# A change to a kernel

A Trainium2 kernel in raw Bass. Each change is traced through the code before it is run; then its result is given, and at the end why.

## The inputs

From the reference program:

~~~python
kernel_name = 'mk_adaln_d1_jaxref_r8_7c14a1'
~~~

The reference program's inputs, by name, type and shape:

~~~text
L0_attn_x: float32 [8, 512, 128]
L0_attn_A: float32 [64, 64]
L0_attn_Bw: float32 [64, 128]
L0_attn_Bb: float32 [64]
L0_attn_Cw: float32 [128, 64]
L0_attn_Cb: float32 [128]
L0_attn_Dw: float32 [128, 128]
L0_attn_Db: float32 [128]
L0_attn_W_ih: float32 [384, 128]
L0_attn_b_ih: float32 [384]
L0_attn_W_hh: float32 [384, 128]
L0_attn_b_hh: float32 [384]
L0_attn_proj_w: float32 [128, 128]
L0_attn_proj_b: float32 [128]
L0_attn_gate_w: float32 [2, 128]
L0_attn_gate_b: float32 [2]
L0_ffn_gate_w: float32 [8, 128]
L0_ffn_w1: float32 [8, 128, 512]
L0_ffn_b1: float32 [8, 512]
L0_ffn_w2: float32 [8, 512, 128]
L0_ffn_b2: float32 [8, 128]
L0_c: float32 [8, 128]
L0_wmod: float32 [128, 768]
~~~

## The kernel

This version passes the check below.

~~~python
import concourse.bass as bass
from concourse import mybir
from contextlib import ExitStack
F32 = mybir.dt.float32
BF16 = mybir.dt.bfloat16
ALU = mybir.AluOpType
ACT = mybir.ActivationFunctionType
AX = mybir.AxisListType
P = 128
B = 8
T = 16
NT = 32
SSM = 64
E = 8
FC = 4
EPS = 1e-5
ZS_COLS = 2 * B
BANK = 512
WIDE = 96
KB = 3
W_HH, W_IH, W_B, W_DG = 0, 3 * P, 6 * P, 7 * P
W_PROJ = W_DG + P + 2
W_ROUTE = W_PROJ + P
W_MOD = W_ROUTE + E
W_ALL = W_MOD + 6 * P
BI_ALL = 2 * P + 2
CB_N, CB_IH, CB_HH = 0, 2, 5
CB_ALL = 8
C_ID, C_SCORE = 0, P
C_ALL = C_SCORE + E
Y_S, Y_G, Y_R = 0, P, P + 2
FFN0 = 10
SEED_STEPS = 6
BIAS_STEPS = 9
LOOP_FIRST, LOOP_TURNS = 4, 13
def adaln_kernel(nc, x, silu_in, weights, ssm_weights, w1, b1, w2, b2, col_bias, bias_a, bias_b,
                 bias_const, const, out):
    ctx = ExitStack()
    with ctx:
        def sb(name, shape, dt=F32):
            return ctx.enter_context(nc.sbuf_tensor(name, shape, dt))
        def bank(name):
            return ctx.enter_context(nc.psum_tensor(name, [P, 512], F32))
        def sem(name):
            return ctx.enter_context(nc.semaphore(name))
        x_sb = sb("x_sb", [P, NT * P])
        w_sb = sb("w_sb", [P, W_ALL])
        ws_sb = sb("ws_sb", [P, 2 * P])
        w1_sb = sb("w1_sb", [P, E * FC * P])
        w2_sb = sb("w2_sb", [P, E * FC * P])
        b1_sb = sb("b1_sb", [P, E * FC])
        b2_sb = sb("b2_sb", [P, E * P])
        cb_sb = sb("cb_sb", [P, CB_ALL])
        gate_bias = sb("gate_bias", [P, 3])
        r_seed = sb("r_seed", [P, P])
        n_seed = sb("n_seed", [P, 2 * P])
        zs_seed = sb("zs_seed", [P, T * ZS_COLS])
        const_sb = sb("const_sb", [P, C_ALL])
        ba_sb = sb("ba_sb", [KB, BI_ALL])
        bb_sb = sb("bb_sb", [KB, BI_ALL])
        bc_sb = sb("bc_sb", [KB, KB])
        part_f = sb("part_f", [KB, BI_ALL])
        part_b = sb("part_b", [KB, BI_ALL], BF16)
        bias_bf = sb("bias_bf", [KB, BI_ALL], BF16)
        ones_bf = sb("ones_bf", [KB, P], BF16)
        ct_sb = sb("ct_sb", [P, B])
        ct_sig = sb("ct_sig", [P, B])
        ct_tok = sb("ct_tok", [P, P])
        mod = sb("mod", [P, 6 * P])
        mod_a = sb("mod_a", [P, 2 * P])
        mod_s = sb("mod_s", [P, 2 * P])
        h_hist = sb("h_hist", [P, 2, P])
        h_scan = sb("h_scan", [P, 2, 3 * WIDE])
        zeros = sb("zeros", [P, P])
        s_hist = sb("s_hist", [P, 2, P])
        r_fac = sb("r_fac", [P, 2, B, 2])
        z_fac = sb("z_fac", [P, 2, 2, B, 3])
        nhn = sb("nhn", [P, 2, B, 3])
        eps = sb("eps", [P, 1])
        half = sb("half", [P, 1])
        st1 = sb("st1", [P, 6])
        ve1 = sb("ve1", [P, 1])
        ve2 = sb("ve2", [P, 1])
        mv1 = sb("mv1", [P, 2])
        rs1 = sb("rs1", [P, 1])
        xn1 = sb("xn1", [P, P])
        xc1 = sb("xc1", [P, P])
        h1 = sb("h1", [P, P])
        h1T = sb("h1T", [P, 2, P])
        g_sb = sb("g_sb", [P, 2])
        yr_sb = sb("yr_sb", [P, P])
        mix = sb("mix", [P, P])
        mixg = sb("mixg", [P, P])
        x1_sb = sb("x1_sb", [P, 2, P])
        st2 = sb("st2", [P, 6])
        mv2 = sb("mv2", [P, 2])
        rs2 = sb("rs2", [P, 1])
        xn2 = sb("xn2", [P, P])
        xc2 = sb("xc2", [P, P])
        h2 = sb("h2", [P, P])
        h2T = sb("h2T", [P, 2, P])
        lmax = sb("lmax", [P, 1])
        ld = sb("ld", [P, E])
        sp = sb("sp", [P, E])
        sn = sb("sn", [P, E])
        rn = sb("rn", [P, E])
        ex = sb("ex", [P, E])
        esum = sb("esum", [P, 1])
        prob = sb("prob", [P, 1])
        score = sb("score", [P, E])
        top = sb("top", [P, 1])
        sel = sb("sel", [P, 2, E])
        hid_a = sb("hid_a", [P, 2, P])
        hid_b = sb("hid_b", [P, 2, P])
        acc = sb("acc", [P, 2, P])
        accg = sb("accg", [P, P])
        o_sb = sb("o_sb", [P, 2, P])
        nr_bank = [bank("nr_bank0"), bank("nr_bank1")]
        zs_bank = bank("zs_bank")
        hid_bank = [bank("hid_bank_a"), bank("hid_bank_b")]
        y_bank = [bank("y_bank0"), bank("y_bank1")]
        work = bank("work")
        c_loaded, s_loaded, m_loaded = sem("c_loaded"), sem("s_loaded"), sem("m_loaded")
        x0_loaded, w_loaded, x_loaded = sem("x0_loaded"), sem("w_loaded"), sem("x_loaded")
        w1_loaded, w2_loaded = sem("w1_loaded"), sem("w2_loaded")
        bias_loaded, b_loaded = sem("bias_loaded"), sem("b_loaded")
        bias_step, ones_set = sem("bias_step"), sem("ones_set")
        ct_sig_done, ct_done, ct_ready = sem("ct_sig_done"), sem("ct_done"), sem("ct_ready")
        mod_filled, mod_copied, mod_step, mod_ready = (
            sem("mod_filled"), sem("mod_copied"), sem("mod_step"), sem("mod_ready"))
        state_zeroed, half_set, hist_ready = sem("state_zeroed"), sem("half_set"), sem("hist_ready")
        r_ready, z_ready, hn_ready = sem("r_ready"), sem("z_ready"), sem("hn_ready")
        sigr_ready, sig_ready = sem("sigr_ready"), sem("sig_ready")
        r_seeded, n_seeded, zs_seeded, seed_step = sem("r_seeded"), sem("n_seeded"), sem("zs_seeded"), sem("seed_step")
        pre_n_ready, hs_ready, tanh_ready, h_ready = (
            sem("pre_n_ready"), sem("hs_ready"), sem("tanh_ready"), sem("h_ready"))
        ve1_done, ve2_done, rs1_ready, rs2_ready = sem("ve1_done"), sem("ve2_done"), sem("rs1_ready"), sem("rs2_ready")
        ln1_step, ln1_ready, h1_step, h1_ready = sem("ln1_step"), sem("ln1_ready"), sem("h1_step"), sem("h1_ready")
        h1T_filled, h1T_ready = sem("h1T_filled"), sem("h1T_ready")
        y_filled, gates_ready, yr_ready, mix_ready = (
            sem("y_filled"), sem("gates_ready"), sem("yr_ready"), sem("mix_ready"))
        mixg_done, x1_ready, ln2_step, ln2_ready = sem("mixg_done"), sem("x1_ready"), sem("ln2_step"), sem("ln2_ready")
        h2_step, h2_ready, h2T_filled, h2T_ready = sem("h2_step"), sem("h2_ready"), sem("h2T_filled"), sem("h2T_ready")
        logits_filled, lmax_done, ld_ready, sp_ready = (
            sem("logits_filled"), sem("lmax_done"), sem("ld_ready"), sem("sp_ready"))
        route_step, prob_done, sel_ready = sem("route_step"), sem("prob_done"), sem("sel_ready")
        y_seeded, w1a_ready, w1b_ready, relu_a_ready, relu_b_ready = (
            sem("y_seeded"),
            sem("w1a_ready"), sem("w1b_ready"), sem("relu_a_ready"), sem("relu_b_ready"))
        w2_done, acc_done, accg_done, o_ready, stored = (
            sem("w2_done"), sem("acc_done"), sem("accg_done"), sem("o_ready"),
            [sem("stored0"), sem("stored1")])
        def ge(eng, s, n):
            if not isinstance(n, int) or n > 0:
                eng.wait_ge(s, n)
        def exists(tile):
            return not isinstance(tile, int) or 0 <= tile < NT
        def slots(eng, slot):
            for c in range(LOOP_FIRST):
                slot(c, c % 2, c // 2)
            with eng.Fori(0, LOOP_TURNS) as i:
                for q in range(2):
                    slot(i * 2 + (LOOP_FIRST + q), q, i + LOOP_FIRST // 2)
            for c in range(LOOP_FIRST + 2 * LOOP_TURNS, NT + 2):
                slot(c, c % 2, c // 2)
        def ffn_steps(c, q, t, lag):
            n = t - FFN0 - lag
            back = 0
            while n < 0:
                n += T
                back += 1
            return c - 1 - back, (q + 1 + back) % 2, n
        def tail(c, t):
            return isinstance(c, int) and c >= NT and (c, t) != (NT, 0)
        def hidden(block_b, c, t, s):
            banks = nr_bank if tail(c, t) and s % 2 else hid_bank
            return banks[block_b][:, 0:P]
        def prev(q, t):
            return (q, (t - 1) * B) if t else (1 - q, (T - 1) * B)
        def r_cols(q, t, width=B):
            return nr_bank[1 - q][:, 2 * P + t * B:2 * P + t * B + width]
        def n_pairs(q, t, width=B):
            return nr_bank[q][:, 2 * t * B:2 * (t * B + width)].rearrange("p (b k) -> p b k", k=2)
        def h_now(k, width=B):
            return h_scan[:, k, 0:3 * width].rearrange("p (b m) -> p b m", m=3)[:, :, 2]
        def z_cols(q, t, width=B):
            at = (q * T + t) * ZS_COLS
            return slice(at, min(at + width, BANK))
        def s_cols(q, t):
            at = (q * T + t) * ZS_COLS + B
            return slice(at, at + B)
        def zs_half(q):
            return zs_bank[:, q * T * ZS_COLS:(q + 1) * T * ZS_COLS]
        mod_sa, mod_ca, mod_ga, mod_sb, mod_cb, mod_gb = (mod[:, k * P:(k + 1) * P] for k in range(6))
        ident = const_sb[:, C_ID:C_ID + P]
        ones_tok = ones_bf[:, :]
        block = ctx.enter_context(nc.Block())
        @block.sync
        def _(eng):
            eng.dma_start(ct_sb[:, :], silu_in[:, :]).then_inc(c_loaded, 16)
            eng.dma_start(x_sb[:, 0:2 * P], x[:, 0:2 * P]).then_inc(x0_loaded, 16)
            eng.dma_start(cb_sb[:, :], col_bias[:, :]).then_inc(s_loaded, 16)
            eng.dma_start(const_sb[:, :], const[:, :]).then_inc(s_loaded, 16)
            eng.dma_start(w_sb[:, 0:W_MOD], weights[:, 0:W_MOD]).then_inc(w_loaded, 16)
            eng.dma_start(ws_sb[:, :], ssm_weights[:, :]).then_inc(w_loaded, 16)
            eng.dma_start(ba_sb[:, :], bias_a[:, :]).then_inc(bias_loaded, 16)
            eng.dma_start(bb_sb[:, :], bias_b[:, :]).then_inc(bias_loaded, 16)
            eng.dma_start(bc_sb[:, :], bias_const[:, :]).then_inc(bias_loaded, 16)
            eng.dma_start(x_sb[:, 2 * P:], x[:, 2 * P:]).then_inc(x_loaded, 16)
            eng.dma_start(b1_sb[:, :], b1[:, :]).then_inc(b_loaded, 16)
            eng.dma_start(b2_sb[:, :], b2[:, :]).then_inc(b_loaded, 16)
            eng.dma_start(w1_sb[:, :], w1[:, :]).then_inc(w1_loaded, 16)
            eng.dma_start(w2_sb[:, :], w2[:, :]).then_inc(w2_loaded, 16)
            def slot(c, q, pair):
                j = c - 2
                if exists(j):
                    ge(eng, o_ready, j + 1)
                    if isinstance(j, int):
                        dst = out[:, j * P:(j + 1) * P]
                    else:
                        dst = out[:, bass.ds(j * P, P)]
                    eng.dma_start(dst, o_sb[:, q, :]).then_inc(stored[q], 16)
            slots(eng, slot)
            for q in range(2):
                eng.wait_ge(stored[q], 16 * NT // 2)
        @block.gpsimd
        def _(eng):
            eng.memset(h_scan[:, :, :], 0.0).then_inc(state_zeroed, 1)
            eng.memset(nhn[:, :, :, :], 0.0).then_inc(state_zeroed, 1)
            eng.memset(r_fac[:, :, :, 0], 0.0).then_inc(state_zeroed, 1)
            eng.memset(z_fac[:, :, 0, :, 0], 0.0).then_inc(state_zeroed, 1)
            eng.memset(z_fac[:, :, 0, :, 1], -1.0).then_inc(state_zeroed, 1)
            eng.memset(s_hist[:, :, :], 0.0).then_inc(state_zeroed, 1)
            eng.memset(zeros[:, :], 0.0).then_inc(half_set, 1)
            eng.memset(half[:, :], -0.5).then_inc(half_set, 1)
            eng.memset(eps[:, :], EPS).then_inc(half_set, 1)
            eng.wait_ge(half_set, 3)
            def rstd(j, mv, ve, rs, step, ve_done, rs_ready):
                ge(eng, step, 2 * j + 2)
                nc.gpsimd.tensor_tensor(ve[:, :], mv[:, 1:2], eps[:, :], ALU.add).then_inc(ve_done, 1)
                ge(eng, ve_done, j + 1)
                nc.gpsimd.tensor_tensor(rs[:, :], ve[:, :], half[:, :], ALU.pow).then_inc(rs_ready, 1)
            def pre_rstd(j):
                rstd(j, mv1, ve1, rs1, ln1_step, ve1_done, rs1_ready)
            def pre_modulate(j):
                ge(eng, ln1_ready, j + 1)
                ge(eng, h1T_filled, j)
                nc.gpsimd.tensor_tensor(xc1[:, :], xn1[:, :], mod_ca, ALU.mult).then_inc(h1_step, 1)
                ge(eng, h1_step, j + 1)
                nc.gpsimd.tensor_tensor(h1[:, :], xc1[:, :], mod_sa, ALU.add).then_inc(h1_ready, 1)
            def slot(c, q, pair):
                if exists(c + 1):
                    pre_rstd(c + 1)
                j = c - 1
                if exists(j):
                    ge(eng, mix_ready, j + 1)
                    nc.gpsimd.tensor_tensor(mixg[:, :], mix[:, :], mod_ga, ALU.mult).then_inc(mixg_done, 1)
                    ge(eng, mixg_done, j + 1)
                    xs = x_sb[:, j * P:(j + 1) * P] if isinstance(j, int) else x_sb[:, bass.ds(j * P, P)]
                    nc.gpsimd.tensor_tensor(x1_sb[:, 1 - q, :], mixg[:, :], xs, ALU.add).then_inc(x1_ready, 1)
                if exists(c + 1):
                    pre_modulate(c + 1)
                if exists(j):
                    rstd(j, mv2, ve2, rs2, ln2_step, ve2_done, rs2_ready)
                    ge(eng, ln2_ready, j + 1)
                    nc.gpsimd.tensor_tensor(xc2[:, :], xn2[:, :], mod_cb, ALU.mult).then_inc(h2_step, 1)
                    ge(eng, h2_step, j + 1)
                    nc.gpsimd.tensor_tensor(h2[:, :], xc2[:, :], mod_sb, ALU.add).then_inc(h2_ready, 1)
                j = c - 2
                if exists(j):
                    ge(eng, acc_done, E * (j + 1))
                    ge(eng, o_ready, j)
                    nc.gpsimd.tensor_tensor(accg[:, :], acc[:, q, :], mod_gb, ALU.mult).then_inc(accg_done, 1)
                    ge(eng, accg_done, j + 1)
                    ge(eng, stored[q], pair * 16 - 16)
                    nc.gpsimd.tensor_tensor(o_sb[:, q, :], accg[:, :], x1_sb[:, q, :], ALU.add).then_inc(o_ready, 1)
            pre_rstd(0)
            eng.wait_ge(mod_step, 1)
            pre_modulate(0)
            eng.wait_ge(mod_ready, 1)
            slots(eng, slot)
        @block.scalar
        def _(eng):
            eng.dma_start(w_sb[:, W_MOD:], weights[:, W_MOD:]).then_inc(m_loaded, 16)
            eng.wait_ge(c_loaded, 16)
            nc.scalar.activation(ct_sig[:, :], ct_sb[:, :], ACT.Sigmoid).then_inc(ct_sig_done, 1)
            for k in range(2):
                eng.wait_ge(mod_filled, k + 1)
                nc.scalar.copy(mod[:, k * 3 * P:(k + 1) * 3 * P],
                               nr_bank[k][:, 0:3 * P]).then_inc(mod_copied, 1)
            def pre_transposed(j, q):
                ge(eng, h1T_filled, j + 1)
                nc.scalar.copy(h1T[:, q, :], work[:, 0:P]).then_inc(h1T_ready, 1)
            def seed_r(q):
                nc.scalar.copy(r_cols(q, 0, P), r_seed[:, :]).then_inc(r_seeded, 1)
            def seed_zs(q):
                nc.scalar.copy(zs_half(q), zs_seed[:, :]).then_inc(zs_seeded, 1)
            def exponentials(j):
                ge(eng, ld_ready, j + 1)
                ge(eng, sel_ready, j)
                nc.scalar.activation(sp[:, :], ld[:, :], ACT.Sigmoid).then_inc(sp_ready, 1)
                nc.scalar.activation(sn[:, :], ld[:, :], ACT.Sigmoid, scale=-1.0).then_inc(sp_ready, 1)
            def slot(c, q, pair):
                if isinstance(c, int) and c == 1:
                    eng.wait_ge(mod_filled, 5)
                    eng.wait_ge(b_loaded, 32)
                for t in range(T):
                    g = c * T + t
                    if exists(c):
                        ge(eng, r_ready, g + 1)
                        nc.scalar.activation(r_fac[:, t % 2, :, 1], r_cols(q, t),
                                             ACT.Sigmoid).then_inc(sigr_ready, 1)
                        if t == 12 and exists(c - 1):
                            exponentials(c - 1)
                        ge(eng, z_ready, g + 1)
                        nc.scalar.activation(z_fac[:, t % 2, :, :, 2],
                                             zs_bank[:, z_cols(q, t, ZS_COLS)].rearrange("p (g b) -> p g b", b=B),
                                             ACT.Sigmoid).then_inc(sig_ready, 1)
                        ge(eng, pre_n_ready, g + 1)
                        nc.scalar.activation(nhn[:, t % 2, :, 0:3:2],
                                             n_pairs(q, t)[:, :, 1:2].to_broadcast([P, B, 2]),
                                             ACT.Tanh).then_inc(tanh_ready, 1)
                        if t == 3 and exists(c + 1):
                            seed_r(1 - q)
                        if t == 5 and exists(c + 1):
                            ge(eng, hs_ready, g + 1)
                            seed_zs(1 - q)
                    elif t == 12 and exists(c - 1):
                        exponentials(c - 1)
                    j, jq, s = ffn_steps(c, q, t, 0)
                    if exists(j) and s % 2 == 0:
                        e = s // 2
                        ge(eng, acc_done, E * j + e - 1)
                        nc.scalar.copy(y_bank[e % 2][:, 0:P], b2_sb[:, e * P:(e + 1) * P]).then_inc(y_seeded, 1)
                    j, jq, s = ffn_steps(c, q, t, 0)
                    if exists(j):
                        ge(eng, w1a_ready, j * T + s + 1)
                        u = s // 2 * FC + s % 2 * 2
                        nc.scalar.activation(hid_a[:, s % 2, :], hidden(0, c, t, s), ACT.Relu,
                                             bias=b1_sb[:, u:u + 1]).then_inc(relu_a_ready, 1)
                    if exists(c + 1):
                        if t == 7:
                            pre_transposed(c + 1, 1 - q)
                    j = c - 1
                    if exists(j):
                        if t == 2:
                            ge(eng, y_filled, j + 1)
                            nc.scalar.activation(g_sb[:, :], work[:, Y_G:Y_G + 2], ACT.Sigmoid).then_inc(gates_ready, 1)
                            ge(eng, gates_ready, j + 1)
                            nc.scalar.activation(yr_sb[:, :], work[:, Y_R:Y_R + P], ACT.Copy,
                                                 scale=g_sb[:, 1:2]).then_inc(yr_ready, 1)
                        if t == 9:
                            ge(eng, h2T_filled, j + 1)
                            nc.scalar.copy(h2T[:, 1 - q, :], work[:, 0:P]).then_inc(h2T_ready, 1)
            eng.wait_ge(seed_step, SEED_STEPS)
            eng.wait_ge(mod_copied, 2)
            seed_r(0)
            eng.wait_ge(mod_filled, 3)
            seed_zs(0)
            pre_transposed(0, 0)
            slots(eng, slot)
        @block.vector
        def _(eng):
            eng.wait_ge(ct_sig_done, 1)
            nc.vector.tensor_tensor(ct_sig[:, :], ct_sig[:, :], ct_sb[:, :], ALU.mult).then_inc(ct_done, 1)
            eng.wait_ge(ct_done, 1)
            nc.vector.tensor_copy(ct_tok[:, :].rearrange("p (t b) -> p t b", b=B),
                                  ct_sig[:, :].unsqueeze(1).to_broadcast([P, T, B])).then_inc(ct_ready, 1)
            def layer_norm(j, xs, st, mv, rs, xn, step, rs_ready, ready, part):
                if part == 0:
                    nc.vector.bn_stats(st[:, :], xs).then_inc(step, 1)
                if part == 1:
                    if isinstance(j, int):
                        ge(eng, step, 2 * j + 1)
                    nc.vector.bn_aggr(mv[:, :], st[:, :]).then_inc(step, 1)
                if part == 2:
                    ge(eng, rs_ready, j + 1)
                    nc.vector.tensor_scalar(xn[:, :], xs, mv[:, 0:1], rs[:, 0:1],
                                            ALU.subtract, ALU.mult).then_inc(ready, 1)
            def pre(j, part):
                xs = x_sb[:, j * P:(j + 1) * P] if isinstance(j, int) else x_sb[:, bass.ds(j * P, P)]
                if part == 2:
                    ge(eng, h1_step, j)
                layer_norm(j, xs, st1, mv1, rs1, xn1, ln1_step, rs1_ready, ln1_ready, part)
            eng.wait_ge(x0_loaded, 16)
            for part in range(3):
                pre(0, part)
            eng.wait_ge(s_loaded, 32)
            eng.wait_ge(half_set, 3)
            nc.vector.tensor_tensor(gate_bias[:, :], cb_sb[:, CB_IH:CB_IH + 3], cb_sb[:, CB_HH:CB_HH + 3],
                                    ALU.add).then_inc(seed_step, 1)
            eng.wait_ge(seed_step, 1)
            nc.vector.tensor_scalar(r_seed[:, :], zeros[:, :], gate_bias[:, 0:1], None, ALU.add).then_inc(seed_step, 1)
            seed_v = zs_seed[:, :].rearrange("p (t g b) -> p t g b", g=2, b=B)
            zero_v = zeros[:, :].rearrange("p (t b) -> p t b", b=B)
            seed_n = n_seed[:, :].rearrange("p (c k) -> p c k", k=2)
            for g in range(2):
                nc.vector.tensor_scalar(seed_v[:, :, g, :], zero_v, gate_bias[:, 1 + g:2 + g], None,
                                        ALU.add).then_inc(seed_step, 1)
                nc.vector.tensor_scalar(seed_n[:, :, g], zeros[:, :], cb_sb[:, CB_N + g:CB_N + g + 1], None,
                                        ALU.add).then_inc(seed_step, 1)
            eng.wait_ge(seed_step, SEED_STEPS)
            eng.wait_ge(mod_copied, 1)
            nc.vector.tensor_scalar(mod_ca, mod_ca, 1.0, None, ALU.add).then_inc(mod_step, 1)
            def seed_n_part(q, part):
                half = slice(part * P, (part + 1) * P)
                nc.vector.tensor_copy(nr_bank[q][:, half], n_seed[:, half]).then_inc(n_seeded, 1)
            seed_n_part(0, 0)
            seed_n_part(0, 1)
            eng.wait_ge(mod_copied, 2)
            gates = mod[:, :].rearrange("p (s k n) -> p s k n", k=3, n=P)[:, :, 2, :]
            ma = mod_a[:, :].rearrange("p (s n) -> p s n", n=P)
            ms = mod_s[:, :].rearrange("p (s n) -> p s n", n=P)
            nc.vector.tensor_scalar(mod_cb, mod_cb, 1.0, None, ALU.add).then_inc(mod_step, 1)
            nc.vector.tensor_scalar(ms, gates, 0.0, 2.0, ALU.is_ge, ALU.mult).then_inc(mod_step, 1)
            nc.vector.scalar_tensor_tensor(out=ma, in0=gates, scalar=-1.0, in1=gates,
                                           op0=ALU.mult, op1=ALU.max).then_inc(mod_step, 1)
            eng.wait_ge(mod_step, 4)
            nc.vector.tensor_scalar(ma, ma, 0.25, None, ALU.max).then_inc(mod_step, 1)
            eng.wait_ge(mod_step, 5)
            nc.vector.scalar_tensor_tensor(out=gates, in0=ms, scalar=-1.0, in1=ma,
                                           op0=ALU.add, op1=ALU.mult).then_inc(mod_ready, 1)
            nc.vector.memset(ones_bf[:, :], 1.0).then_inc(ones_set, 1)
            eng.wait_ge(state_zeroed, 6)
            def bias_part(n):
                if n == 0:
                    eng.wait_ge(bias_loaded, 48)
                    nc.vector.tensor_tensor(part_f[:, :], ba_sb[:, :], bb_sb[:, :], ALU.add).then_inc(bias_step, 1)
                    return
                eng.wait_ge(bias_step, n)
                k, what = divmod(n - 1, 3)
                mask = bc_sb[:, k:k + 1]
                if what == 0:
                    nc.vector.tensor_copy(part_b[:, :], part_f[:, :]).then_inc(bias_step, 1)
                if what == 1 and k == 0:
                    nc.vector.tensor_scalar(bias_bf[:, :], part_b[:, :], mask, None, ALU.mult).then_inc(bias_step, 1)
                if what == 1 and k > 0:
                    nc.vector.scalar_tensor_tensor(out=bias_bf[:, :], in0=part_b[:, :], scalar=mask,
                                                   in1=bias_bf[:, :], op0=ALU.mult, op1=ALU.add).then_inc(bias_step, 1)
                if what == 2:
                    nc.vector.tensor_tensor(part_f[:, :], part_f[:, :], part_b[:, :],
                                            ALU.subtract).then_inc(bias_step, 1)
            def route(j, jq, t):
                if t == 10:
                    ge(eng, logits_filled, j + 1)
                    nc.vector.reduce_max(lmax[:, :], work[:, 0:E], AX.X).then_inc(lmax_done, 1)
                if t == 11:
                    ge(eng, lmax_done, j + 1)
                    nc.vector.tensor_scalar(ld[:, :], work[:, 0:E], lmax[:, 0:1], None,
                                            ALU.subtract).then_inc(ld_ready, 1)
                    ge(eng, ld_ready, j + 1)
                    nc.vector.scalar_tensor_tensor(out=score[:, :], in0=ld[:, :], scalar=0.0,
                                                   in1=const_sb[:, C_SCORE:C_SCORE + E],
                                                   op0=ALU.is_ge, op1=ALU.mult).then_inc(route_step, 1)
                if t == 12:
                    ge(eng, route_step, 5 * j + 1)
                    nc.vector.reduce_max(top[:, :], score[:, :], AX.X).then_inc(route_step, 1)
                    ge(eng, sp_ready, 2 * j + 2)
                    nc.vector.reciprocal(rn[:, :], sn[:, :]).then_inc(route_step, 1)
                    ge(eng, route_step, 5 * j + 3)
                    nc.vector.tensor_tensor(ex[:, :], sp[:, :], rn[:, :], ALU.mult).then_inc(route_step, 1)
                if t == 13:
                    ge(eng, route_step, 5 * j + 5)
                    nc.vector.reciprocal(prob[:, :], esum[:, :]).then_inc(prob_done, 1)
                    ge(eng, prob_done, j + 1)
                    nc.vector.tensor_scalar(sel[:, jq, :], score[:, :], top[:, 0:1], prob[:, 0:1],
                                            ALU.is_equal, ALU.mult).then_inc(sel_ready, 1)
            def route_sum(j):
                ge(eng, route_step, 5 * j + 4)
                nc.vector.reduce_sum(esum[:, :], ex[:, :], AX.X).then_inc(route_step, 1)
            def add_expert(c, q, t):
                j, jq, s = ffn_steps(c, q, t, 4)
                if exists(j) and s % 2 == 0:
                    e = s // 2
                    ge(eng, w2_done, j * T + 2 * e + 2)
                    if e == 0:
                        ge(eng, sel_ready, j + 1)
                        nc.vector.tensor_scalar(acc[:, jq, :], y_bank[0][:, 0:P], sel[:, jq, 0:1], None,
                                                ALU.mult).then_inc(acc_done, 1)
                    else:
                        ge(eng, acc_done, E * j + e)
                        nc.vector.scalar_tensor_tensor(out=acc[:, jq, :], in0=y_bank[e % 2][:, 0:P],
                                                       scalar=sel[:, jq, e:e + 1], in1=acc[:, jq, :],
                                                       op0=ALU.mult, op1=ALU.add).then_inc(acc_done, 1)
            def slot(c, q, pair):
                if isinstance(c, int) and c == 1:
                    eng.wait_ge(x_loaded, 16)
                for t in range(T):
                    g = c * T + t
                    pq, pc = prev(q, t)
                    k = t % 2
                    cols = slice(t * B, (t + 1) * B)
                    if exists(c):
                        ge(eng, sigr_ready, g + 1)
                        ge(eng, hn_ready, g + 1)
                        pairs = nr_bank[q][:, 2 * t * B:2 * (t + 1) * B]
                        nc.vector.tensor_tensor_scan(pairs, r_fac[:, k, :, :].rearrange("p b k -> p (b k)"), pairs,
                                                     0.0, ALU.mult, ALU.add).then_inc(pre_n_ready, 1)
                    if exists(c):
                        if t in (1, 2) and exists(c + 1):
                            seed_n_part(1 - q, t - 1)
                    if exists(c - 1) and t == 13:
                        route_sum(c - 1)
                    add_expert(c, q, t)
                    if exists(c):
                        ge(eng, sig_ready, g + 1)
                        nc.vector.tensor_tensor(s_hist[0:SSM, q, cols], zs_bank[0:SSM, s_cols(q, t)],
                                                z_fac[0:SSM, k, 1, :, 2], ALU.mult).then_inc(hs_ready, 1)
                        ge(eng, tanh_ready, g + 1)
                        nc.vector.tensor_tensor_scan(h_scan[:, k, 0:3 * B],
                                                     z_fac[:, k, 0, :, :].rearrange("p b m -> p (b m)"),
                                                     nhn[:, k, :, :].rearrange("p b m -> p (b m)"),
                                                     0.0, ALU.mult, ALU.add).then_inc(h_ready, 1)
                        ge(eng, h_ready, g + 1)
                        nc.vector.tensor_copy(nhn[:, 1 - k, :, 1], h_now(k))
                        nc.vector.tensor_copy(h_hist[:, q, cols], h_now(k)).then_inc(hist_ready, 1)
                    if isinstance(c, int) and c == 0 and t < BIAS_STEPS:
                        bias_part(t)
                    j, jq, s = ffn_steps(c, q, t, 0)
                    if exists(j):
                        ge(eng, w1b_ready, j * T + s + 1)
                        u = s // 2 * FC + s % 2 * 2 + 1
                        nc.vector.tensor_scalar(hid_b[:, s % 2, :], hidden(1, c, t, s), b1_sb[:, u:u + 1], 0.0,
                                                ALU.add, ALU.max).then_inc(relu_b_ready, 1)
                    if exists(c - 1) and 10 <= t <= 13:
                        route(c - 1, 1 - q, t)
                    if exists(c + 1) and t in (1, 2, 4):
                        pre(c + 1, min(t - 1, 2))
                    j = c - 1
                    if exists(j):
                        if t == 3:
                            ge(eng, yr_ready, j + 1)
                            ge(eng, mixg_done, j)
                            nc.vector.scalar_tensor_tensor(out=mix[:, :], in0=work[:, Y_S:Y_S + P],
                                                           scalar=g_sb[:, 0:1], in1=yr_sb[:, :],
                                                           op0=ALU.mult, op1=ALU.add).then_inc(mix_ready, 1)
                        if t in (5, 6, 7):
                            if t == 5:
                                ge(eng, x1_ready, j + 1)
                            if t == 7:
                                ge(eng, h2_step, j)
                            layer_norm(j, x1_sb[:, 1 - q, :], st2, mv2, rs2, xn2, ln2_step, rs2_ready, ln2_ready, t - 5)
            slots(eng, slot)
        @block.tensor
        def _(eng):
            mm = nc.tensor.matmul
            eng.wait_ge(ct_ready, 1)
            eng.wait_ge(m_loaded, 16)
            for k in range(2):
                wm = w_sb[:, W_MOD + k * 3 * P:W_MOD + (k + 1) * 3 * P]
                mm(nr_bank[k][:, 0:3 * P], ct_tok[:, :], wm, start=True, stop=True)
                mm(nr_bank[k][:, 3 * P:BANK], ct_tok[:, :], wm[:, 0:BANK - 3 * P],
                   start=False, stop=True, skip_group_check=True).then_inc(mod_filled, 1)
            mm(zs_bank[:, :], ct_tok[:, :], w_sb[:, W_MOD:W_MOD + BANK], start=True, stop=True).then_inc(mod_filled, 1)
            def pre(j, q, part):
                if part == 0:
                    ge(eng, h1_ready, j + 1)
                    nc.tensor.transpose(work[:, 0:P], h1[:, :], ident).then_inc(h1T_filled, 1)
                if part == 1:
                    ge(eng, n_seeded, 2 * j + 2)
                    ge(eng, h1T_ready, j + 1)
                    mm(n_pairs(q, 0, P)[:, :, 1], w_sb[:, W_IH + 2 * P:W_IH + 3 * P], h1T[:, q, :],
                       start=False, stop=True, skip_group_check=True)
                if part == 2:
                    ge(eng, r_seeded, j + 1)
                    mm(r_cols(q, 0, P), w_sb[:, W_IH:W_IH + P], h1T[:, q, :],
                       start=False, stop=True, skip_group_check=True)
                if part in (3, 4):
                    g = part - 3
                    w = (W_IH + P, W_B)[g]
                    ge(eng, zs_seeded, j + 1)
                    mm(zs_half(q).rearrange("p (t g b) -> p t g b", g=2, b=B)[:, :, g, :], w_sb[:, w:w + P],
                       h1T[:, q, :], start=False, stop=True, skip_group_check=True)
            eng.wait_ge(s_loaded, 32)
            pre(0, 0, 0)
            for y in y_bank:
                mm(y[:, 0:P], ct_tok[:, :], w_sb[:, W_MOD:W_MOD + P], start=True, stop=True).then_inc(mod_filled, 1)
            eng.wait_ge(w_loaded, 32)
            for part in range(1, 5):
                pre(0, 0, part)
            eng.wait_ge(state_zeroed, 6)
            def state_space(q, t, pq, pc):
                return mm(zs_bank[:, s_cols(q, t)], ws_sb[:, 0:P], s_hist[:, pq, pc:pc + B],
                   start=False, stop=True, skip_group_check=True)
            loaded = []
            def second_layer(c, q, t):
                j, jq, s = ffn_steps(c, q, t, 1)
                if exists(j):
                    if not loaded:
                        eng.wait_ge(w2_loaded, 16)
                        loaded.append(1)
                    e = s // 2
                    y = y_bank[e % 2][:, 0:P]
                    if s % 2 == 0:
                        ge(eng, y_seeded, E * j + e + 1)
                    u = (e * FC + s % 2 * 2) * P
                    ge(eng, relu_a_ready, j * T + s + 1)
                    mm(y, hid_a[:, s % 2, :], w2_sb[:, u:u + P], start=False, stop=True, skip_group_check=True)
                    ge(eng, relu_b_ready, j * T + s + 1)
                    mm(y, hid_b[:, s % 2, :], w2_sb[:, u + P:u + 2 * P], start=False, stop=True,
                       skip_group_check=True).then_inc(w2_done, 1)
            def slot(c, q, pair):
                if isinstance(c, int) and c == 1:
                    eng.wait_ge(bias_step, BIAS_STEPS)
                    eng.wait_ge(ones_set, 1)
                for t in range(T):
                    g = c * T + t
                    pq, pc = prev(q, t)
                    if exists(c):
                        ge(eng, h_ready, g)
                        h = h_now((t + 1) % 2, WIDE)
                        mm(r_cols(q, t, WIDE), w_sb[:, W_HH:W_HH + P], h,
                           start=False, stop=True, skip_group_check=True).then_inc(r_ready, 1)
                        if t == 4 and exists(c + 1):
                            ge(eng, r_seeded, c + 2)
                        mm(n_pairs(q, t, WIDE)[:, :, 0], w_sb[:, W_HH + 2 * P:W_HH + 3 * P], h,
                           start=False, stop=True, skip_group_check=True).then_inc(hn_ready, 1)
                        z_at = z_cols(q, t, WIDE)
                        if t == 6 and exists(c + 1):
                            ge(eng, zs_seeded, c + 2)
                        mm(zs_bank[:, z_at], w_sb[:, W_HH + P:W_HH + 2 * P], h[:, 0:z_at.stop - z_at.start],
                           start=False, stop=True, skip_group_check=True)
                        state_space(q, t, pq, pc).then_inc(z_ready, 1)
                    if not tail(c, t):
                        second_layer(c, q, t)
                    j = c - 1
                    if exists(j):
                        jq = 1 - q
                        if t == 0:
                            ge(eng, ld_ready, j)
                            mm(work[:, 0:2 * P + 2], ones_tok, bias_bf[:, :],
                               start=True, stop=False)
                            mm(work[:, 0:P + 2], h1T[:, jq, :], w_sb[:, W_DG:W_DG + P + 2], start=False, stop=False)
                        if t == 1:
                            ge(eng, hist_ready, c * T)
                            mm(work[:, Y_R:Y_R + P], h_hist[:, jq, 0:P], w_sb[:, W_PROJ:W_PROJ + P],
                               start=False, stop=False)
                        if t == 2:
                            mm(work[:, Y_S:Y_S + P], s_hist[:, jq, :], ws_sb[:, P:2 * P],
                               start=False, stop=True).then_inc(y_filled, 1)
                        if t == 9:
                            ge(eng, h2_ready, j + 1)
                            if exists(c + 1):
                                ge(eng, h1T_ready, c + 2)
                            nc.tensor.transpose(work[:, 0:P], h2[:, :], ident).then_inc(h2T_filled, 1)
                        if t == 10:
                            ge(eng, h2T_ready, j + 1)
                            mm(work[:, 0:E], h2T[:, jq, :], w_sb[:, W_ROUTE:W_ROUTE + E],
                               start=True, stop=True).then_inc(logits_filled, 1)
                    if exists(c + 1):
                        if t == 7:
                            ge(eng, mix_ready, c)
                            pre(c + 1, 1 - q, 0)
                    j, jq, s = ffn_steps(c, q, t, 0)
                    u = (s // 2 * FC + s % 2 * 2) * P
                    if exists(j):
                        if not loaded:
                            eng.wait_ge(w1_loaded, 16)
                        if s == 0:
                            ge(eng, h2T_ready, j + 1)
                        mm(hidden(0, c, t, s), w1_sb[:, u:u + P], h2T[:, jq, :],
                           start=True, stop=True).then_inc(w1a_ready, 1)
                    if exists(j):
                        mm(hidden(1, c, t, s), w1_sb[:, u + P:u + 2 * P], h2T[:, jq, :],
                           start=True, stop=True).then_inc(w1b_ready, 1)
                    if exists(c + 1) and t in (8, 11, 12, 13):
                        if t == 8:
                            ge(eng, sigr_ready, g + 1)
                        if t == 11:
                            ge(eng, tanh_ready, g + 1)
                        if t >= 12:
                            ge(eng, hs_ready, g + 1)
                        pre(c + 1, 1 - q, max(t - 9, 1))
                    if tail(c, t):
                        second_layer(c, q, t)
            slots(eng, slot)
def kernel(**inputs):
    import numpy as np
    import concourse.bacc as bacc
    from concourse.bass_utils import run_bass_kernel_spmd
    a = {k.removeprefix("L0_"): np.asarray(v) for k, v in inputs.items()}
    f32 = np.float32
    def zeros(*shape):
        return np.zeros(shape, f32)
    x = a["attn_x"].reshape(B, NT, T, P).transpose(2, 0, 1, 3).reshape(P, NT * P)
    bw = zeros(P, P)
    bw[:, 0:SSM] = a["attn_Bw"].T
    weights = np.concatenate([a["attn_W_hh"].T, a["attn_W_ih"].T, bw, a["attn_Dw"].T, a["attn_gate_w"].T,
                              a["attn_proj_w"].T, a["ffn_gate_w"].T, a["wmod"]], axis=1)
    ssm_weights = zeros(P, 2 * P)
    ssm_weights[0:SSM, 0:SSM] = a["attn_A"].T
    ssm_weights[0:SSM, P:2 * P] = a["attn_Cw"].T
    w1 = a["ffn_w1"].transpose(1, 0, 2).reshape(P, E * FC * P)
    w2 = a["ffn_w2"].reshape(E, FC, P, P).transpose(2, 0, 1, 3).reshape(P, E * FC * P)
    b1 = a["ffn_b1"].reshape(E * FC, P).T
    bb = zeros(P)
    bb[0:SSM] = a["attn_Bb"]
    b_ih, b_hh = a["attn_b_ih"].reshape(3, P), a["attn_b_hh"].reshape(3, P)
    col_bias = np.stack([b_hh[2], b_ih[2], b_ih[0], b_ih[1], bb, b_hh[0], b_hh[1], zeros(P)], axis=1)
    def rows(*parts):
        return np.tile(np.concatenate(parts), (KB, 1))
    bias_a = rows(a["attn_Cb"], a["attn_gate_b"], a["attn_proj_b"])
    bias_b = rows(a["attn_Db"], zeros(2), zeros(P))
    part_mask = np.eye(KB, dtype=f32)
    const = zeros(P, C_ALL)
    const[:, C_ID:C_ID + P] = np.eye(P, dtype=f32)
    const[:, C_SCORE:C_SCORE + E] = np.arange(E, 0, -1, dtype=f32)
    arrays = dict(x=x, silu_in=a["c"].T, weights=weights, ssm_weights=ssm_weights, w1=w1, b1=b1, w2=w2, b2=np.tile(a["ffn_b2"].reshape(-1), (P, 1)),
                  col_bias=col_bias, bias_a=bias_a, bias_b=bias_b, bias_const=part_mask, const=const)
    nc = bacc.Bacc("TRN2", target_bir_lowering=False, num_devices=1)
    feeds, args = {}, []
    for name, array in arrays.items():
        array = np.ascontiguousarray(array)
        feeds[f"in_{name}"] = array
        args.append(nc.dram_tensor(f"in_{name}", array.shape, mybir.dt.from_np(array.dtype),
                                   kind="ExternalInput").ap())
    args.append(nc.dram_tensor("out_0", (P, NT * P), F32, kind="ExternalOutput").ap())
    adaln_kernel(nc, *args)
    r = run_bass_kernel_spmd(nc, [feeds], core_ids=[0])
    o = np.asarray(r.results[0]["out_0"]).reshape(T, B, NT, P)
    return np.ascontiguousarray(o.transpose(1, 2, 0, 3).reshape(B, NT * T, P))
~~~

## The check

Each version is built for the chip and then run in the instruction-level simulator with its race detector on. The run must end, and the outputs must be finite and agree with the reference within bounds. A version can fail by a data race, a semaphore race, a deadlock, NaN or inf, wrong values, a read of memory that it has not written, or a refusal by the build. The simulator fills memory that was never written with NaN and refuses most reads of bytes that still belong to an earlier tile.

## Change 1, to the kernel above

~~~diff
--- before.py
+++ after.py
@@ -124,7 +124,7 @@
         x0_loaded, w_loaded, x_loaded = sem("x0_loaded"), sem("w_loaded"), sem("x_loaded")
         w1_loaded, w2_loaded = sem("w1_loaded"), sem("w2_loaded")
         bias_loaded, b_loaded = sem("bias_loaded"), sem("b_loaded")
-        bias_step, ones_set = sem("bias_step"), sem("ones_set")
+        bias_step, ones_set, ws_cleared = sem("bias_step"), sem("ones_set"), sem("ws_cleared")
         ct_sig_done, ct_done, ct_ready = sem("ct_sig_done"), sem("ct_done"), sem("ct_ready")
         mod_filled, mod_copied, mod_step, mod_ready = (
             sem("mod_filled"), sem("mod_copied"), sem("mod_step"), sem("mod_ready"))
@@ -202,7 +202,9 @@
             eng.dma_start(cb_sb[:, :], col_bias[:, :]).then_inc(s_loaded, 16)
             eng.dma_start(const_sb[:, :], const[:, :]).then_inc(s_loaded, 16)
             eng.dma_start(w_sb[:, 0:W_MOD], weights[:, 0:W_MOD]).then_inc(w_loaded, 16)
-            eng.dma_start(ws_sb[:, :], ssm_weights[:, :]).then_inc(w_loaded, 16)
+            eng.wait_ge(ws_cleared, 1)
+            eng.dma_start(ws_sb[0:SSM, 0:SSM], ssm_weights[:, 0:SSM]).then_inc(w_loaded, 16)
+            eng.dma_start(ws_sb[0:SSM, P:2 * P], ssm_weights[:, SSM:SSM + P]).then_inc(w_loaded, 16)
             eng.dma_start(ba_sb[:, :], bias_a[:, :]).then_inc(bias_loaded, 16)
             eng.dma_start(bb_sb[:, :], bias_b[:, :]).then_inc(bias_loaded, 16)
             eng.dma_start(bc_sb[:, :], bias_const[:, :]).then_inc(bias_loaded, 16)
@@ -225,6 +227,7 @@
                 eng.wait_ge(stored[q], 16 * NT // 2)
         @block.gpsimd
         def _(eng):
+            eng.memset(ws_sb[:, :], 0.0).then_inc(ws_cleared, 1)
             eng.memset(h_scan[:, :, :], 0.0).then_inc(state_zeroed, 1)
             eng.memset(nhn[:, :, :, :], 0.0).then_inc(state_zeroed, 1)
             eng.memset(r_fac[:, :, :, 0], 0.0).then_inc(state_zeroed, 1)
@@ -575,7 +578,7 @@
             pre(0, 0, 0)
             for y in y_bank:
                 mm(y[:, 0:P], ct_tok[:, :], w_sb[:, W_MOD:W_MOD + P], start=True, stop=True).then_inc(mod_filled, 1)
-            eng.wait_ge(w_loaded, 32)
+            eng.wait_ge(w_loaded, 48)
             for part in range(1, 5):
                 pre(0, 0, part)
             eng.wait_ge(state_zeroed, 6)
@@ -687,9 +690,7 @@
     bw[:, 0:SSM] = a["attn_Bw"].T
     weights = np.concatenate([a["attn_W_hh"].T, a["attn_W_ih"].T, bw, a["attn_Dw"].T, a["attn_gate_w"].T,
                               a["attn_proj_w"].T, a["ffn_gate_w"].T, a["wmod"]], axis=1)
-    ssm_weights = zeros(P, 2 * P)
-    ssm_weights[0:SSM, 0:SSM] = a["attn_A"].T
-    ssm_weights[0:SSM, P:2 * P] = a["attn_Cw"].T
+    ssm_weights = np.concatenate([a["attn_A"].T, a["attn_Cw"].T], axis=1)
     w1 = a["ffn_w1"].transpose(1, 0, 2).reshape(P, E * FC * P)
     w2 = a["ffn_w2"].reshape(E, FC, P, P).transpose(2, 0, 1, 3).reshape(P, E * FC * P)
     b1 = a["ffn_b1"].reshape(E * FC, P).T
~~~

### Trace

1. The diff, in order.
- Semaphore line: allocates `ws_cleared` beside `bias_step` and `ones_set`.
- Sync block: the single DMA of `ws_sb[:, :]` becomes `eng.wait_ge(ws_cleared, 1)` and two DMAs, into `ws_sb[0:SSM, 0:SSM]` and `ws_sb[0:SSM, P:2 * P]`. Each increments `w_loaded` by 16.
- Gpsimd block: a first instruction `eng.memset(ws_sb[:, :], 0.0).then_inc(ws_cleared, 1)`.
- Tensor block: `wait_ge(w_loaded, 32)` becomes 48.
- Host: `ssm_weights` is the concatenation of `attn_A.T` and `attn_Cw.T` instead of a padded [128, 256] array.

2. Host shapes. The old code assigned `attn_A.T` to a [64, 64] window and `attn_Cw.T` to a [64, 128] window. As matrices they concatenate along axis 1 to [64, 192]. Columns 0..63 hold A.T and columns 64..191 hold Cw.T. The DRAM tensor takes its shape from the array, so `in_ssm_weights` is [64, 192]. A one-dimensional `attn_A` would have broadcast in the old code, giving 64 equal rows, which is not a state matrix. Could the dtype change now that no float32 buffer receives the values? `weights` is already built by a plain concatenate of raw attention inputs and is loaded into an F32 tile, so those inputs are float32. The printed lines give no sign that A or Cw differs from its siblings.

3. DMA shapes. The first has destination [64, 64] and source `ssm_weights[:, 0:SSM]`, [64, 64]. The second has destination `ws_sb[0:64, 128:256]`, [64, 128], and source `ssm_weights[:, SSM:SSM + P]`, that is columns 64..191, [64, 128]. The last index, 191, is inside 192. Source rows are 768 bytes apart with contiguous runs of 256 and 512 bytes, so each run is one descriptor and the count is far below any limit. Destination partitions come from dim 0 and start at 0. Both sides are F32, so no cast is requested from the sync queue.

4. Who writes each byte of `ws_sb` before its first read? `ws_sb` is [128, 256]. Rows 0..63, columns 0..63 get the memset and then A.T. Rows 0..63, columns 64..127 get only the memset. Rows 0..63, columns 128..255 get the memset and then Cw.T. Rows 64..127 get only the memset. These are the values the padded host array carried: zero outside the two windows. No byte remains unwritten, and no NaN enters the matmul contraction over partitions 64..127.

5. Can the memset land after a DMA and erase weights? The memset increments `ws_cleared` on the instruction itself. The Trainium skill's GPSIMD reference says completion requires all eight cores and written data landed in SBUF. The sync queue executes `eng.wait_ge(ws_cleared, 1)` before issuing either DMA. The Trainium skill's DMA page puts the semaphore wait on the issuing sequencer before dispatch. `ws_cleared` has exactly one increment, so value 1 can only mean the memset. The write-after-write pair is ordered.

6. Do the two DMAs collide? Columns 0..63 and 128..255 are disjoint on the same partitions. Their relative completion does not matter.

7. The count on `w_loaded`. Contributors are the `w_sb[:, 0:W_MOD]` load, 16, and two `ws_sb` loads, 32, total 48. No other line increments it; the scalar queue's load of `w_sb[:, W_MOD:]` uses `m_loaded`. The only wait is the tensor one, now 48. Could 48 be reached with one transfer still unfinished? 48 is the full sum, so each of the three must have posted all 16. This avoids the DMA page's hazard, where partial completions of several transfers satisfy a lower value.

8. Readers of `ws_sb`. `state_space` reads `ws_sb[:, 0:P]` in every slot with a tile, first at c = 0, t = 0, again at t = 15 of middle tiles, and last at c = 31, t = 15. The projection at t = 2 reads `ws_sb[:, P:2 * P]` for c = 1 through c = 32. All are on the tensor queue after `eng.wait_ge(w_loaded, 48)`. The chain from the memset is `ws_cleared`, sync wait, DMAs, `w_loaded`, tensor wait, so the memset-only bytes are ordered too. Nothing else touches this tensor. The earlier modulation matmuls, which precede the wait, use only `ct_tok` and `W_MOD` columns, covered by `ct_ready` and `m_loaded`.

9. Can the added sync wait close a cycle? The gpsimd memset is the first instruction in its block and waits on nothing, so the sync queue always proceeds. The transfers delayed behind it are the two ws loads, `bias_loaded`, the rest of x, b1, b2, w1 and w2. None feeds the memset. `c_loaded`, `x0_loaded`, `s_loaded` and the main `w_loaded` transfer are issued before the wait.

10. Neighbours on gpsimd. The next memset writes `h_scan`, a different tensor, followed by the other `state_zeroed` memsets. The waits at `state_zeroed` 6 and `half_set` 3 count only their own increments: six and three as before. The new memset is an F32 SBUF write, legal for GpSimd, with no PSUM operand.

11. Resources. No tensor grows. The semaphore list grows by one and stays under 100 names, against the 256 on the core, of which some are reserved. `ws_cleared` is bound in an enclosing scope before the blocks use it.

12. Weighing. The riskiest new access is the pair of DMA writes over bytes that GpSimd clears, together with tensor reads of bytes only the memset writes. `eng.wait_ge(ws_cleared, 1)` closes the first and `eng.wait_ge(w_loaded, 48)` closes the second through the chain. The contents equal the former padded array. The forecast is that the version ends normally with matching values.

Verdict before the run: it passes the check (chance of passing: 96 in 100).

### Result

The version passed the check. It also gave the right result on a Trainium2 chip.

## Why change 1 passed

A near version failed with a data race:

~~~text
RaceCondition: Serialization hazard (Pool instruction with Q7 core 4 writing SBUF partitions 64-79 then Pool instruction with Q7 core 0 writing SBUF partitions 64-79): the earlier instruction is Pool instruction #10 and engine Pool is only synchronized with Pool instructions through #4 when the current instruction issues; two Q7 cores both reading, or both writing, the same 16 SBUF partitions at the same time can corrupt data and hang the Pool engine (seen on trn2 hardware). Make the Pool engine wait for the earlier instruction's completion before it issues the current one.
Earlier instruction:
[cut]
~~~

From that version to this one:

~~~diff
--- before.py
+++ after.py
@@ -125,5 +125,5 @@
         w1_loaded, w2_loaded = sem("w1_loaded"), sem("w2_loaded")
         bias_loaded, b_loaded = sem("bias_loaded"), sem("b_loaded")
-        bias_step, ones_set = sem("bias_step"), sem("ones_set")
+        bias_step, ones_set, ws_cleared = sem("bias_step"), sem("ones_set"), sem("ws_cleared")
         ct_sig_done, ct_done, ct_ready = sem("ct_sig_done"), sem("ct_done"), sem("ct_ready")
         mod_filled, mod_copied, mod_step, mod_ready = (
@@ -203,4 +203,5 @@
             eng.dma_start(const_sb[:, :], const[:, :]).then_inc(s_loaded, 16)
             eng.dma_start(w_sb[:, 0:W_MOD], weights[:, 0:W_MOD]).then_inc(w_loaded, 16)
+            eng.wait_ge(ws_cleared, 1)
             eng.dma_start(ws_sb[0:SSM, 0:SSM], ssm_weights[:, 0:SSM]).then_inc(w_loaded, 16)
             eng.dma_start(ws_sb[0:SSM, P:2 * P], ssm_weights[:, SSM:SSM + P]).then_inc(w_loaded, 16)
@@ -227,4 +228,5 @@
         @block.gpsimd
         def _(eng):
+            eng.memset(ws_sb[:, :], 0.0).then_inc(ws_cleared, 1)
             eng.memset(h_scan[:, :, :], 0.0).then_inc(state_zeroed, 1)
             eng.memset(nhn[:, :, :, :], 0.0).then_inc(state_zeroed, 1)
@@ -233,6 +235,4 @@
             eng.memset(z_fac[:, :, 0, :, 1], -1.0).then_inc(state_zeroed, 1)
             eng.memset(s_hist[:, :, :], 0.0).then_inc(state_zeroed, 1)
-            eng.memset(ws_sb[SSM:P, :], 0.0).then_inc(state_zeroed, 1)
-            eng.memset(ws_sb[0:SSM, SSM:P], 0.0).then_inc(state_zeroed, 1)
             eng.memset(zeros[:, :], 0.0).then_inc(half_set, 1)
             eng.memset(half[:, :], -0.5).then_inc(half_set, 1)
@@ -425,5 +425,5 @@
                                            op0=ALU.add, op1=ALU.mult).then_inc(mod_ready, 1)
             nc.vector.memset(ones_bf[:, :], 1.0).then_inc(ones_set, 1)
-            eng.wait_ge(state_zeroed, 8)
+            eng.wait_ge(state_zeroed, 6)
             def bias_part(n):
                 if n == 0:
@@ -582,5 +582,5 @@
             for part in range(1, 5):
                 pre(0, 0, part)
-            eng.wait_ge(state_zeroed, 8)
+            eng.wait_ge(state_zeroed, 6)
             def state_space(q, t, pq, pc):
                 return mm(zs_bank[:, s_cols(q, t)], ws_sb[:, 0:P], s_hist[:, pq, pc:pc + B],
~~~

The easiest place to break is between memsets on the Pool queue. By the settled rule, Q7 cores are counted from the operand's start partition. `eng.memset(ws_sb[:, :], 0.0)` starts at partition 0, like the state memsets after it, so core 0 always has 0-15 and core 4 always has 64-79. Each core's work on a partition group stays with that core.

The near version ended its `state_zeroed` memsets with two on `ws_sb`. The first of them, `eng.memset(ws_sb[SSM:P, :], 0.0)`, starts at partition 64, so core 0 writes 64-79. The message pairs this with an earlier Pool write by core 4 on 64-79 and finds no wait in between. Instruction #10 is likely the `s_hist` memset, as the text is cut. The rule comes from the message and the settled core map. The different tensors do not help: the conflict is over partitions.

Clearing the whole tensor creates a second need, since the memset now overlaps both DMA destinations. `eng.wait_ge(ws_cleared, 1)` orders them, and `eng.wait_ge(w_loaded, 48)` carries the order to the matmuls. The near version's two memsets covered only bytes outside the DMA windows, so it did not need that wait. Dropping the wait here is not run.

The trace in hindsight. The forecast was right. Steps 5, 7 and 8 closed the overlap of memset, DMA and matmul correctly. Step 10 is incomplete: it looked at the neighbouring memsets only by tensor, count and legality, and did not map Q7 cores to partitions, which is the risk the near version exposes. The closing fact, start partition 0 in the new memset and its neighbours, was never stated. Step 2's float32 inputs rested on inference from `weights`; the pass settles that for this run.

To carry over. When a Pool memset is added or narrowed to a partition slice, count the Q7 cores from its start partition and compare with every Pool instruction before or after it that has no wait or drain in between, even on other tensors. If the clear overlaps a DMA destination, check for a completion wait before the DMA is issued.
